# A change to a kernel

A Trainium2 kernel in raw Bass. Each change is traced through the code before it is run; then its result is given, and at the end why.

## The inputs

The reference program's inputs, by name, type and shape:

~~~text
x: float32 [2, 512, 128]
ctx_1024: float32 [2, 32, 128]
mask_BxSxS2_bf0: bool [2, 512, 32]
mask_BxS2_bf0: bool [2, 32]
mask_Bx1xSxS2_if1: int32 [2, 1, 512, 32]
L0_attn_qkv_w: float32 [384, 128]
L0_attn_qkv_b: float32 [384]
L0_attn_proj_w: float32 [128, 128]
L0_attn_proj_b: float32 [128]
L0_xattn_Wq: float32 [128, 128]
L0_xattn_bq: float32 [128]
L0_xattn_Wk: float32 [128, 128]
L0_xattn_bk: float32 [128]
L0_xattn_Wv: float32 [128, 128]
L0_xattn_bv: float32 [128]
L0_xattn_Wo: float32 [128, 128]
L0_xattn_bo: float32 [128]
L0_ffn_w1: float32 [512, 128]
L0_ffn_b1: float32 [512]
L0_ffn_w2: float32 [128, 512]
L0_ffn_b2: float32 [128]
L1_attn_Wq: float32 [128, 128]
L1_attn_Wk: float32 [128, 128]
L1_attn_Wv: float32 [128, 128]
L1_attn_Wo: float32 [128, 128]
L1_attn_bo: float32 [128]
L1_xattn_Wv: float32 [128, 128]
L1_xattn_Wk: float32 [128, 128]
L1_xattn_Wq: float32 [128, 128]
L1_xattn_Wo: float32 [128, 128]
L1_xattn_bo: float32 [128]
L1_ffn_W1: float32 [512, 128]
L1_ffn_b1: float32 [512]
L1_ffn_W2: float32 [128, 512]
L1_ffn_b2: float32 [128]
~~~

## The kernel

This version passes the check below. Parts that the changes do not touch are left out, as marked.

~~~python
from contextlib import ExitStack
import numpy as np
import concourse.bass as bass
from concourse import mybir
from concourse.alu_op_type import AluOpType as ALU
F32 = mybir.dt.float32
BF16 = mybir.dt.bfloat16
U8 = mybir.dt.uint8
I32 = mybir.dt.int32
ACT = mybir.ActivationFunctionType
AX = mybir.AxisListType
RMAX = bass.bass_isa.ReduceOp.max
RADD = bass.bass_isa.ReduceOp.add
B, S, D, H, S2, F = 2, 512, 128, 16, 32, 512
HD = D // H
P = 128
NT = B * S // P
TB = S // P
# ... lines 19 to 24 stand in the diff
_c = 0
for _n, _w in (("qkv", 384), ("proj", D), ("xq0", D), ("xk0", D), ("xv0", D), ("xo0", D), ("aq", D), ("ak", D),
               ("av", D), ("ao", D), ("xq1", D), ("xk1", D), ("xv1", D), ("xo1", D)):
    W_AT[_n] = (_c, _c + _w)
# ... lines 29 to 31 left out
C_COLS = 4 + FC
R_AT = {}
_c = 0
for _n, _w in (("qkv_b", 384), ("xbv", D), ("res0", D), ("res1", D), ("res2", D), ("res3", D), ("res4", D), ("res5", D), ("g_b1", F)):
    R_AT[_n] = (_c, _c + _w)
    _c += _w
# ... lines 38 to 44 stand in the diff
K_COLS = _c
def constants():
    k = np.zeros((P, K_COLS), np.float32)
    p = np.arange(P)
    def put(name, a):
        k[:, K_AT[name][0]:K_AT[name][1]] = a.reshape(P, -1)
# ... lines 51 to 63 stand in the diff
    for j in range(4):
        v[:, j, :D] = (p[None, :] // HD == 4 * j + p[:, None] // S2)
        v[:, j, D:] = (np.arange(H)[None, :] == 4 * j + p[:, None] // S2)
# ... lines 67 to 72 stand in the diff
ITEMS = ([(1, 0, h) for h in range(H)] + [(p, b, h) for h in range(H) for p, b in ((2, 0), (1, 1))]
         + [(2, 1, h) for h in range(H)])
def build(nc, x, xT, wT, cols, rows, consts, ctxT, w1, w2, g1, g2, m0, m1, out):
    ctx = ExitStack()
    with ctx:
        def sb(name, shape, dt=F32):
            return ctx.enter_context(nc.sbuf_tensor(name, shape, dt))
        names = {}
        def sem(name):
            if name not in names:
# ... lines 83 to 88 stand in the diff
        C = sb("C", [P, C_COLS])
        R = sb("R", [P, R_COLS])
        K = sb("K", [P, K_COLS])
        XT = [sb(f"XT{i}", [P, T]) for i in range(2)]
        X = [sb(f"X{i}", [P, NT, D]) for i in range(2)]
# ... lines 94 to 96 left out
        mv = sb("mv", [P, NT, 2])
        rstd = sb("rstd", [P, NT])
        half = sb("half", [P, NT])
        varp = sb("varp", [P, NT])
        ATT = sb("ATT", [P, NT, D])
        ATTT = sb("ATTT", [P, T])
        identB = sb("identB", [P, P], BF16)
        causalB = sb("causalB", [P, P], BF16)
        causalTB = sb("causalTB", [P, P], BF16)
        repB = sb("repB", [S2, H * S2], BF16)
# ... lines 107 to 117 stand in the diff
        den = sb("den", [P, B, 2, TB * H])
        sums = sb("sums", [P, B, 2])
# ... lines 120 to 123 left out
        fa = sb("fa", [P, B, TB * H])
# ... lines 125 to 134 left out
        mraw0 = mwords[:, :].bitcast(U8)[:, 0:T]
        mpad = mwords[:, :].bitcast(U8)[:, T:T + B]
        padf = sb("padf", [S2, B])
        mraw1 = sb("mraw1", [S2, T], I32)
# ... lines 139 to 158 stand in the diff
        gsum = sb("gsum", [P, 2])
# ... lines 160 to 169 stand in the diff
        sc1 = sb("sc1", [P, FC])
        isc1 = sb("isc1", [P, FC])
# ... lines 172 to 179 left out
        def k(name):
            return K[:, K_AT[name][0]:K_AT[name][1]]
        def tile(t, n=P):
            return slice(t * n, (t + 1) * n)
        def heads(a):
            return a.unsqueeze(2).to_broadcast([P, a.shape[1], HD])
        def split(a, n):
            return a.rearrange("p (a b) -> p a b", b=n)
        block = ctx.enter_context(nc.Block())
        @block.sync
        def _(sp):
            sp.dma_start(XT[0][:, :], xT).then_inc(sem("xT_loaded"), 16)
            sp.dma_start(w("qkv"), wT[:, 0:384]).then_inc(sem("qkv_loaded"), 16)
            sp.dma_start(C[:, :], cols).then_inc(sem("cols_loaded"), 16)
            sp.dma_start(R[:, :], rows.partition_broadcast(P)).then_inc(sem("rows_loaded"), 16)
            sp.dma_start(K[:, :], consts).then_inc(sem("consts_loaded"), 16)
            sp.dma_start(X[0][:, :, :], x.rearrange("b (t p) d -> p (b t) d", p=P)).then_inc(sem("x_loaded"), 16)
            sp.dma_start(W[:, 384:W_COLS], wT[:, 384:W_COLS]).then_inc(sem("w_loaded"), 16)
            sp.dma_start(CT[:, :], ctxT).then_inc(sem("ctx_loaded"), 16)
            sp.dma_start(mwords[:, :], m0).then_inc(sem("m0_loaded"), 16)
            sp.dma_start(mraw1[:, :], m1).then_inc(sem("m1_loaded"), 16)
            for n, a in (("w1n", w1), ("w2n", w2), ("g1n", g1), ("g2n", g2)):
# ... lines 202 to 208 stand in the diff
        def _(pool):
            chain = [0]
            def step(ins):
                chain[0] += 1
                ins.then_inc(sem("pool_step"), 1)
# ... lines 214 to 220 stand in the diff
            nc.gpsimd.tensor_copy(identB[:, :], k("ident")).then_inc(sem("identB_ready"), 1)
            nc.gpsimd.tensor_copy(causalB[:, :], k("causal"))
            nc.gpsimd.tensor_copy(causalTB[:, :], k("causalT")).then_inc(sem("causal_ready"), 1)
            nc.gpsimd.tensor_copy(repB[:, :], k("rep")[0:S2, :]).then_inc(sem("rep_ready"), 1)
            pool.wait_ge(sem("rows_loaded"), 16)
            pool.wait_ge(sem("x_loaded"), 16)
            nc.gpsimd.tensor_tensor(XB[:, :, :], X[0][:, :, :], row("res0").unsqueeze(1).to_broadcast([P, NT, D]),
                                    ALU.add).then_inc(sem("xb_ready"), 1)
# ... lines 229 to 235 left out
            for b in range(B):
                sl = slice(b * S, (b + 1) * S)
                step(nc.gpsimd.tensor_scalar(mf[:, sl], mraw0[:, sl], padf[:, b:b + 1], NEG, ALU.add, ALU.mult))
            step(nc.gpsimd.tensor_copy(MB[:, 0, :], mf[:, :]))
            step(nc.gpsimd.tensor_scalar(mf[:, :], mraw1[:, :], 0.0, -1e20, ALU.is_equal, ALU.mult))
# ... lines 241 to 251 stand in the diff
            pool.wait_ge(sem("half_set"), 1)
            ln_pool(0)
# ... lines 254 to 256 left out
                nc.gpsimd.partition_all_reduce(gall[:, n:n + 1], gsum[:, n:n + 1], P, RADD).then_inc(sem("gall_ready"), 1)
            pool.wait_ge(sem("xmax_ready"), 1)
# ... lines 259 to 293 stand in the diff
                nc.scalar.activation(xk[:, n, :], ps[:, 7, n * 64:n * 64 + 64], ACT.Identity,
                                     bias=C[:, 3:4] if n == 0 else 0.0).then_inc(sem("xk_ready"), 1)
# ... lines 296 to 301 left out
            for b in range(B):
                act.wait_ge(sem("qkv_biased"), TB * (b + 1))
                sl = QKV[:, b * TB:(b + 1) * TB, 0:2 * D]
                nc.scalar.activation(sl, sl, ACT.Sigmoid).then_inc(sem("fqk_tok"), 1)
            act.wait_ge(sem("eps_set"), 1)
            for b in range(B):
                act.wait_ge(sem("con_psum"), b + 1)
                nc.scalar.activation(fa[:, b, :], ps[:, b, 0:TB * H], ACT.Sigmoid,
                                     bias=eps1[:, 0:1]).then_inc(sem("alloc_ready"), 1)
# ... lines 311 to 318 left out
            for n in range(FC * B):
                j, b = n // B, n % B
                act.wait_ge(sem("fh_psum"), n + 1)
                nc.scalar.activation(HH[:, j * T + b * S:j * T + (b + 1) * S], bank(n % 4), ACT.Relu,
# ... lines 323 to 336 stand in the diff
                    at = 3 * (n % 2)
                    nc.scalar.activation(PE_[:, done % 2, :], ps[:, at:at + 3, :].rearrange("p a b -> p (a b)")[:, 0:HEADW],
                                         ACT.Exp, scale=SCALE).then_inc(sem("aexp_ready"), 1)
# ... lines 340 to 345 left out
            nc.scalar.copy(XQT[:, :], bank(4).bitcast(BF16)).then_inc(sem("gxT_ready"), 1)
            for t in range(NT + 1):
                if t < NT:
                    act.wait_ge(sem("gh_biased"), t + 1)
                    sl = HH[:, t * F:(t + 1) * F]
                    nc.scalar.activation(sl, sl, ACT.Gelu).then_inc(sem("gh_ready"), 1)
                if t >= 1:
# ... lines 353 to 356 left out
                    nc.scalar.copy(HQT[:, u % 2, :], bank(4 + u % 2).bitcast(BF16)[:, 0:F]).then_inc(sem("ghT_ready"), 1)
        @block.vector
        def _(dve):
            chain = [0]
            def step(ins):
                chain[0] += 1
                ins.then_inc(sem("dve_step"), 1)
                dve.wait_ge(sem("dve_step"), chain[0])
            def layer_norm(l, residual):
                dst = X[(l + 1) % 2]
                for b in range(B):
                    for t in range(b * TB, (b + 1) * TB):
                        residual(t)
# ... lines 370 to 407 stand in the diff
                    step(nc.vector.tensor_reduce(wam[:, at:at + FC], split(WN[n][:, :], D), AX.X, ALU.max,
                                                 apply_absolute_value=True))
                    c = FC
# ... lines 411 to 415 left out
                for j in range(c):
                    sl = slice(j * F // c, (j + 1) * F // c)
                    step(nc.vector.tensor_scalar(wtmp[:, sl], WN[n][:, sl], winv[:, at + j:at + j + 1], ROUND, ALU.mult, ALU.add))
                nc.vector.tensor_scalar(WQ[n][:, :], wtmp[:, :], ROUND, None, ALU.subtract).then_inc(sem(n + "_quantised"), 1)
# ... lines 420 to 427 left out
            for n in range(2):
                for b in range(B):
                    dve.wait_ge(sem("xv_psum"), 2 * B)
                    src = ps[:, 6, tile(2 * n + b)]
# ... lines 432 to 439 left out
            for t in range(NT):
                dve.wait_ge(sem("qkv_psum"), t + 1)
                nc.vector.tensor_tensor(QKV[:, t, :], ps[:, 4 + t % 4, 0:3 * D], row("qkv_b"), ALU.add).then_inc(sem("qkv_biased"), 1)
            for b in range(B):
                dve.wait_ge(sem("fqk_ready"), b + 1)
                sl = slice(b * S, (b + 1) * S)
                nc.vector.tensor_scalar(QE[:, sl], QT[:, sl], 1e-6, None, ALU.add)
                nc.vector.tensor_scalar(KE[:, sl], KT[:, sl], 1e-6, None, ALU.add)
                nc.vector.tensor_scalar(wden[:, b, 0, :], k("head16"), ksum[:, b:b + 1], None, ALU.mult)
                step(nc.vector.tensor_scalar(wden[:, b, 1, :], k("head16"), qsum[:, b:b + 1], None, ALU.mult))
                nc.vector.scalar_tensor_tensor(wden[:, b, :, :], k("head16").unsqueeze(1).to_broadcast([P, 2, H]), 1e-6,
                                               wden[:, b, :, :], ALU.mult, ALU.add).then_inc(sem("wden_ready"), 1)
# ... lines 452 to 458 left out
                    step(nc.vector.tensor_tensor(wcon[:, b, a, :], ps[:, 2 + b, tile(a, H)], k("head16"), ALU.mult))
                    step(nc.vector.tensor_reduce(sums[:, b, a:a + 1], wcon[:, b, a, :], AX.X, ALU.add))
                    step(nc.vector.tensor_scalar(sums[:, b, a:a + 1], sums[:, b, a:a + 1], 1e-6, None, ALU.add))
                    last = nc.vector.tensor_scalar(wcon[:, b, a, :], k("head16"), sums[:, b, a:a + 1], None, ALU.mult)
# ... lines 463 to 475 left out
            for b in range(B):
                dve.wait_ge(sem("kv_psum"), b + 1)
                nc.vector.tensor_tensor(kvm[:, b, :], ps[:, 4 + b, 0:D], k("headblk"), ALU.mult).then_inc(sem("kvm_ready"), 1)
                step(nc.vector.reciprocal(zr[:, b, :], ps[:, 4 + b, D:D + H]))
                dve.wait_ge(sem("alloc_ready"), b + 1)
                step(nc.vector.scalar_tensor_tensor(fa[:, b, :], fa[:, b, :], float(S), den[:, b, 0, :], ALU.mult, ALU.mult))
                step(nc.vector.tensor_tensor(split(fa[:, b, :], H), split(fa[:, b, :], H),
                                             zr[:, b, :].unsqueeze(1).to_broadcast([P, TB, H]), ALU.mult))
# ... lines 484 to 490 stand in the diff
            quantise_int8("w1n", True, 0)
            quantise_int8("w2n", False, FC)
            for n, g in enumerate(("g1n", "g2n")):
# ... lines 494 to 496 left out
            for n, g in enumerate(("g1n", "g2n")):
# ... lines 498 to 500 left out
                step(nc.vector.tensor_scalar(wtmp[:, :], WN[g][:, :], winv[:, 5 + n:6 + n], 1.0, ALU.mult, ALU.min))
                step(nc.vector.tensor_scalar(wtmp[:, :], wtmp[:, :], -1.0, ROUND, ALU.max, ALU.add))
                step(nc.vector.tensor_scalar(WQ[g][:, :], wtmp[:, :], ROUND, None, ALU.subtract))
                nc.vector.tensor_copy(WQ[g][:, 0:2], WQ[g][:, 0:2]).then_inc(sem(g + "_quantised"), 1)
# ... lines 505 to 519 stand in the diff
            step(nc.vector.tensor_scalar(bq1[:, :], bq1[:, :], ROUND, ROUND, ALU.add, ALU.subtract))
            nc.vector.tensor_tensor(bq1[:, :], bq1[:, :], sc1[:, :], ALU.mult).then_inc(sem("f1_scales"), 1)
            for n in range(FC * B):
# ... lines 523 to 531 left out
            for j in range(FC):
                sl = slice(j * T, (j + 1) * T)
                step(nc.vector.tensor_scalar(HH[:, sl], HH[:, sl], fs[:, 7:8], ROUND, ALU.mult, ALU.add))
                nc.vector.tensor_scalar(HQ[:, sl], HH[:, sl], ROUND, 255.0, ALU.subtract, ALU.min).then_inc(sem("hq_ready"), 1)
# ... lines 536 to 539 left out
            step(nc.vector.tensor_scalar(brow[:, :], brow[:, :], ROUND, ROUND, ALU.add, ALU.subtract))
# ... lines 541 to 579 stand in the diff
            cross(4, 1)
            layer_norm(4, attn_residual(4, 4))
# ... lines 582 to 588 stand in the diff
            step(nc.vector.tensor_scalar(tsc[:, 0, :], tsc[:, 0, :], ws[:, 5:6], None, ALU.mult))
            for t in range(NT):
                last = nc.vector.tensor_scalar(xqf[:, tile(t)], X[1][:, t, :], tsc[:, 1, t:t + 1], ROUND, ALU.mult, ALU.add)
            step(last)
            nc.vector.tensor_scalar(XQ[:, :], xqf[:, :], ROUND, 127.0, ALU.subtract, ALU.min).then_inc(sem("gx_ready"), 1)
            for t in range(NT + 1):
                if t < NT:
                    dve.wait_ge(sem("gh_psum"), t + 1)
                    nc.vector.scalar_tensor_tensor(HH[:, t * F:(t + 1) * F], bank(t % 4), tsc[:, 0, t:t + 1], row("g_b1"),
                                                   ALU.mult, ALU.add).then_inc(sem("gh_biased"), 1)
# ... lines 599 to 616 left out
        def _(pe):
            mm = nc.tensor.matmul
            def project(dst, name, src, b):
# ... lines 620 to 669 stand in the diff
                mm(ps[:, 7, n * 64:n * 64 + 64], w(f"xk{n}"), CT[:, :], start=True, stop=True).then_inc(sem("xk_psum"), 1)
# ... lines 671 to 683 left out
            for t in range(NT):
                if t >= 4:
                    pe.wait_ge(sem("qkv_biased"), t - 3)
                mm(ps[:, 4 + t % 4, 0:3 * D], XT[0][:, tile(t)], w("qkv"), start=True, stop=True).then_inc(sem("qkv_psum"), 1)
# ... lines 688 to 710 left out
            pe.wait_ge(sem("qkv_biased"), NT)
# ... lines 712 to 734 left out
            for n, g in enumerate(("w1n", "w2n", "g1n", "g2n")):
                pe.wait_ge(sem(g + "_quantised"), 1)
                for j in range(FC):
# ... lines 738 to 744 stand in the diff
                    pe.wait_ge(sem("fh_ready"), n - 3)
                mm(bank(n % 4), WQT["w1n"][:, tile(j)], XQT[:, b * S:(b + 1) * S], start=True, stop=True).then_inc(sem("fh_psum"), 1)
            mm(ps[:, 4, 0:D], ws[:, FC:FC + 1].to_broadcast([P, P]), k("ident"), start=True, stop=True).then_inc(sem("srow_psum"), 1)
            pe.wait_ge(sem("hq_ready"), FC)
            for b in range(B):
                for i in range(TB):
                    t = b * TB + i
# ... lines 752 to 768 stand in the diff
            count = {1: 0, 2: 0}
            freed = []
            pending = []
            def weigh(b, h, c):
                pe.wait_ge(sem("aexp_ready"), c + 1)
                for i in range(TB):
                    o = ps[:, 6 + i // 2, ((i % 2) * H + h) * (HD + 1):((i % 2) * H + h + 1) * (HD + 1)]
                    for kt in range(i + 1):
                        at = COL2[kt] + (i - kt) * P
                        last = mm(o, PE_[:, c % 2, at:at + P], VA[:, b * TB + kt, h, :], start=(kt == 0), stop=(kt == i))
                last.then_inc(sem("pv_done"), 1)
            for n, (pas, b, h) in enumerate(ITEMS):
                if pas == 2 and h == 0:
# ... lines 782 to 812 stand in the diff
                freed.append(("max_ready" if pas == 1 else "aexp_ready", count[pas]))
# ... lines 814 to 828 left out
            for t in range(NT + 2):
                if t < NT:
                    if t >= 4:
                        pe.wait_ge(sem("gh_biased"), t - 3)
                    mm(bank(t % 4), XQT[:, tile(t)], WQT["g1n"][:, :], start=True, stop=True).then_inc(sem("gh_psum"), 1)
# ... lines 834 to 846 left out
                        last = mm(bank(6 + u // TB)[:, tile(u % TB)], HQT[:, u % 2, tile(j)], WQT["g2n"][:, tile(j)],
                                  start=(j == 0), stop=(j == FC - 1))
# ... lines 849 to 883 left out
~~~

## The check

Each version is built for the chip and then run in the instruction-level simulator with its race detector on. The run must end, and the outputs must be finite and agree with the reference within bounds. A version can fail by a data race, a semaphore race, a deadlock, NaN or inf, wrong values, a read of memory that it has not written, or a refusal by the build. The simulator fills memory that was never written with NaN and refuses most reads of bytes that still belong to an earlier tile.

## Change 1, to the kernel above

~~~diff
--- before.py
+++ after.py
@@ -19,6 +19,7 @@
 T = B * S
 FC = F // P
 SCALE = 1.0 / float(np.sqrt(HD))
+ATTN = {0: 0, 1: 1, 3: 2, 4: 3}
 ROUND = 1.5 * 2.0 ** 23
 NEG = -1e30
 W_AT = {}
@@ -38,7 +39,7 @@
 R_COLS = _c
 K_AT = {}
 _c = 0
-for _n, _w in (("ident", P), ("headblk", P), ("head16", H), ("group", 4), ("causal", P), ("causalT", P), ("sel", 4 * P),
+for _n, _w in (("ident", P), ("headblk", P), ("head16", H), ("pairmask", 2), ("causal", P), ("causalT", P),
                ("blkK", H * S2), ("blkV", 4 * (D + H)), ("rep", H * S2)):
     K_AT[_n] = (_c, _c + _w)
     _c += _w
@@ -51,13 +52,10 @@
     put("ident", np.eye(P))
     put("headblk", (p[:, None] // HD == p[None, :] // HD))
     put("head16", (p[:, None] // HD == np.arange(H)[None, :]))
-    put("group", (p[:, None] // HD % 4 == np.arange(4)[None, :]))
+    put("pairmask", (p[:, None] // HD % 2 == np.arange(2)[None, :])
+        & ((p[:, None] < 16 * PRODUCTS) | ((p[:, None] // 16 == PRODUCTS) & (p[:, None] % HD < 3))))
     put("causal", np.where(p[None, :] > p[:, None], NEG, 0.0))
     put("causalT", np.where(p[:, None] > p[None, :], NEG, 0.0))
-    sel = np.zeros((P, 4, P))
-    for g in range(4):
-        sel[g::32, g, :] = 1.0
-    put("sel", sel)
     hk = np.arange(H * S2)
     put("blkK", (p[:, None] // HD == hk[None, :] // S2))
     v = np.zeros((P, 4, D + H))
@@ -67,6 +65,11 @@
     put("blkV", v)
     put("rep", np.where(p[:, None] < S2, p[:, None] == hk[None, :] % S2, 0.0))
     return k
+PRODUCTS = 6
+STACKS = ((0, 3, 0, 0), (3, 2, 0, 1), (5, 1, 0, 2))
+PAIRS = H // 2
+ROWS1 = 16 * PRODUCTS
+ROWS2 = ROWS1 + 16
 COL1 = {3: 0, 2: 512, 0: 896, 1: 1024}
 COL2 = {0: 0, 1: 512, 3: 896, 2: 1024}
 HEADW = 1280
@@ -83,6 +86,7 @@
                 names[name] = ctx.enter_context(nc.semaphore(name))
             return names[name]
         ps = ctx.enter_context(nc.psum_tensor("ps", [P, 8, 512], F32))
+        bounce = nc.dram_tensor("bounce", (2, B, P, 3, S), BF16, kind="Internal").ap()
         def bank(n):
             return ps[:, n, :]
         W = sb("W", [P, W_COLS])
@@ -107,11 +111,25 @@
         eps1 = sb("eps1", [P, 1])
         HH = sb("HH", [P, FC * T])
         QKV = HH[:, 0:NT * 3 * D].rearrange("p (t c) -> p t c", t=NT)
-        KG = HH[:, :].rearrange("p (g n) -> p g n", g=4)
+        KS = HH[:, :].bitcast(BF16).rearrange("p (h n) -> p h n", h=PAIRS)
+        scratch = sb("scratch", [P, 3 * T])
+        KT, QE, KE = (scratch[:, i * T:(i + 1) * T] for i in range(3))
+        SS = scratch[:, 0:T].rearrange("p (a h k) -> p a h k", a=2, h=H)
+        PP = scratch[:, T:2 * T].rearrange("p (a n) -> p a n", a=2)
+        PT = scratch[:, 2 * T:3 * T].rearrange("p (a n) -> p a n", a=2)
+        parts = scratch[:, :].bitcast(BF16).rearrange("p (a c n) -> p a c n", a=2, c=3)
+        QC, KC = parts[:, 0], parts[:, 1]
+        KUall = [sb(f"KU{u}", [P, PAIRS * T], BF16) for u in range(2)]
+        KU = [a[:, :].rearrange("p (h n) -> p h n", h=PAIRS) for a in KUall]
+        HQ = KUall[0][:, 0:FC * T]
+        XQ = KUall[0][:, 4 * T:5 * T]
+        XQT = KUall[0][:, 5 * T:6 * T]
+        xqf = KUall[0][:, 6 * T:8 * T].bitcast(F32)
+        WNAMES = ("w1n", "w2n", "g1n", "g2n")
+        WN = {n: KUall[1][:, 2 * F * i:2 * F * (i + 1)].bitcast(F32) for i, n in enumerate(WNAMES)}
+        WQ = {n: KUall[1][:, F * (8 + i):F * (9 + i)] for i, n in enumerate(WNAMES)}
+        wtmp = KUall[1][:, 12 * F:14 * F].bitcast(F32)
         QT = sb("QT", [P, T])
-        KT = sb("KT", [P, T])
-        QE = sb("QE", [P, T])
-        KE = sb("KE", [P, T])
         qsum = sb("qsum", [P, B])
         ksum = sb("ksum", [P, B])
         wden = sb("wden", [P, B, 2, H])
@@ -139,20 +157,17 @@
         mf = sb("mf", [S2, T])
         MB = sb("MB", [S2, 2, T], BF16)
         xmax = sb("xmax", [P, NT, H])
-        SS = sb("SS", [P, 2, H, S2])
-        PP = sb("PP", [P, 2, H * S2])
-        PT = sb("PT", [P, 2, H * S2])
         xz = sb("xz", [P, 2, H])
         xv = sb("xv", [P, 2, H])
         VA = sb("VA", [P, NT, H, HD + 1])
-        negm = sb("negm", [P, NT, P])
-        negmT = sb("negmT", [P, T])
+        rest = sb("rest", [P, 2, S])
+        QS = sb("QS", [P, PAIRS, T], BF16)
+        negm = sb("negm", [P, NT, H])
+        nrest = sb("nrest", [P, 2, TB * H])
+        NS = sb("NS", [P, NT, H, HD], BF16)
         PE_ = sb("PE_", [P, 2, HEADW])
         rz = sb("rz", [P, TB * H])
-        WN = {n: sb(n, [P, F]) for n in ("w1n", "w2n", "g1n", "g2n")}
-        WQ = {n: sb(n + "q", [P, F], BF16) for n in WN}
         WQT = {n: sb(n + "t", [P, F], BF16) for n in WN}
-        wtmp = sb("wtmp", [P, F])
         wam = sb("wam", [P, 8])
         ws = sb("ws", [P, 8])
         winv = sb("winv", [P, 8])
@@ -160,10 +175,6 @@
         gall = sb("gall", [P, 2])
         fs = sb("fs", [P, 16])
         fall = sb("fall", [P, 2])
-        xqf = sb("xqf", [P, T])
-        XQ = sb("XQ", [P, T], BF16)
-        XQT = sb("XQT", [P, T], BF16)
-        HQ = sb("HQ", [P, FC * T], BF16)
         HQT = sb("HQT", [P, 2, F], BF16)
         hmax = sb("hmax", [P, 8])
         bq1 = sb("bq1", [P, FC])
@@ -202,7 +213,21 @@
                 src = a.rearrange("(j p) d -> p j d", p=P) if a.shape[0] == F else a
                 dst = split(WN[n][:, :], D) if a.shape[0] == F else WN[n][:, :]
                 sp.dma_start(dst, src).then_inc(sem(n + "_loaded"), 16)
-            sp.wait_ge(sem("ln5_applied"), NT)
+            sp.wait_ge(sem("ks_ones"), 1)
+            for b in range(B):
+                sl = slice(b * S, (b + 1) * S)
+                for n, (name, src, dst) in enumerate((("q", QC, QS), ("k", KC, KS))):
+                    sp.wait_ge(sem(f"{name}_split"), b + 1)
+                    sp.dma_start(bounce[n, b, :, :, :], src[:, :, sl]).then_inc(sem(f"{name}_out{b}"), 16)
+                for n, (name, src, dst) in enumerate((("q", QC, QS), ("k", KC, KS))):
+                    sp.wait_ge(sem(f"{name}_out{b}"), 16)
+                    stored = bounce[n, b, :, :, :].rearrange("(h r) c n -> c r h n", r=16)
+                    for at, count, part_q, part_k in STACKS:
+                        for i in range(count):
+                            part = part_q + i if n == 0 else part_k
+                            sp.dma_start(dst[16 * (at + i):16 * (at + i) + 16, :, sl], stored[part, :, :, :]
+                                         ).then_inc(sem(f"{name}_stacked{b}"), 16)
+            sp.wait_ge(sem("ln_applied"), NT * 5 + NT)
             sp.dma_start(out.rearrange("b (t p) d -> p (b t) d", p=P), X[0][:, :, :]).then_inc(sem("stored"), 16)
             sp.wait_ge(sem("stored"), 16)
         @block.gpsimd
@@ -214,7 +239,7 @@
                 pool.wait_ge(sem("pool_step"), chain[0])
             nc.gpsimd.memset(half[:, :], -0.5).then_inc(sem("half_set"), 1)
             nc.gpsimd.memset(ones[:, :], 1.0).then_inc(sem("ones_set"), 1)
-            nc.gpsimd.memset(negm[:, :, :], 0.0).then_inc(sem("negm_cleared"), 1)
+            nc.gpsimd.memset(NS[:, :, :, :], 0.0).then_inc(sem("ns_cleared"), 1)
             nc.gpsimd.memset(eps1[:, :], 1e-6).then_inc(sem("eps_set"), 1)
             nc.gpsimd.memset(VA[:, :, :, HD:HD + 1], 1.0).then_inc(sem("va_ones"), 1)
             pool.wait_ge(sem("consts_loaded"), 16)
@@ -241,11 +266,11 @@
             nc.gpsimd.tensor_copy(MB[:, 1, :], mf[:, :]).then_inc(sem("masks_ready"), 1)
             def ln_pool(l):
                 for b in range(B):
-                    pool.wait_ge(sem(f"ln{l}_var"), b + 1)
+                    pool.wait_ge(sem("ln_var"), B * l + b + 1)
                     sl = slice(b * TB, (b + 1) * TB)
-                    nc.gpsimd.tensor_tensor(rstd[:, sl], varp[:, sl], half[:, sl], ALU.pow).then_inc(sem(f"ln{l}_rstd"), 1)
+                    nc.gpsimd.tensor_tensor(rstd[:, sl], varp[:, sl], half[:, sl], ALU.pow).then_inc(sem("ln_rstd"), 1)
                 if l in (0, 2, 3, 4):
-                    pool.wait_ge(sem(f"ln{l}_applied"), NT)
+                    pool.wait_ge(sem("ln_applied"), NT * l + NT)
                     nc.gpsimd.tensor_tensor(XB[:, :, :], X[(l + 1) % 2][:, :, :],
                                             row(f"res{l + 1}").unsqueeze(1).to_broadcast([P, NT, D]),
                                             ALU.add).then_inc(sem("xb_ready"), 1)
@@ -259,35 +284,38 @@
             nc.gpsimd.partition_all_reduce(fall[:, 0:1], fs[:, 0:1], P, RMAX).then_inc(sem("xall_ready"), 1)
             pool.wait_ge(sem("hmax_ready"), 1)
             nc.gpsimd.partition_all_reduce(fall[:, 1:2], fs[:, 1:2], P, RMAX).then_inc(sem("hall_ready"), 1)
+            pool.wait_ge(sem("hq_ready"), FC)
+            nc.gpsimd.memset(KS[ROWS1:P, :, :], 1.0).then_inc(sem("ks_ones"), 1)
+            pool.wait_ge(sem("ks_ones"), 1)
             for l in range(2, 6):
                 ln_pool(l)
         @block.scalar
         def _(act):
             def xt_copy(l):
                 for b in range(B):
-                    act.wait_ge(sem(f"xT{l}_psum"), b + 1)
-                    nc.scalar.copy(XT[l % 2][:, b * S:(b + 1) * S], bank(4 + b)).then_inc(sem(f"xT{l}_ready"), 1)
+                    act.wait_ge(sem("xT_psum"), B * (l - 1) + b + 1)
+                    nc.scalar.copy(XT[l % 2][:, b * S:(b + 1) * S], bank(4 + b)).then_inc(sem("xT_ready"), 1)
             def att_copy(l):
                 for b in range(B):
-                    act.wait_ge(sem(f"attT{l}_psum"), b + 1)
-                    nc.scalar.copy(ATTT[:, b * S:(b + 1) * S], bank(4 + b)).then_inc(sem(f"attT{l}_ready"), 1)
+                    act.wait_ge(sem("attT_psum"), B * ATTN[l] + b + 1)
+                    nc.scalar.copy(ATTT[:, b * S:(b + 1) * S], bank(4 + b)).then_inc(sem("attT_ready"), 1)
             def cross(l, n):
                 if n == 0:
                     pass
                 for b in range(B):
-                    act.wait_ge(sem(f"xq{n}_psum"), b + 1)
+                    act.wait_ge(sem("xq_psum"), B * n + b + 1)
                     nc.scalar.activation(QT[:, b * S:(b + 1) * S], bank(b), ACT.Identity,
-                                         bias=C[:, 2:3] if n == 0 else 0.0).then_inc(sem(f"xq{n}_ready"), 1)
+                                         bias=C[:, 2:3] if n == 0 else 0.0).then_inc(sem("xq_ready"), 1)
                 for t in range(NT):
-                    act.wait_ge(sem(f"xs{n}_shifted"), t + 1)
+                    act.wait_ge(sem("xs_shifted"), NT * n + t + 1)
                     if t >= 2:
-                        act.wait_ge(sem(f"xp{n}_transposed"), t - 1)
+                        act.wait_ge(sem("xp_transposed"), NT * n + t - 1)
                     nc.scalar.activation(PP[:, t % 2, :], SS[:, t % 2, :, :].rearrange("p h k -> p (h k)"), ACT.Exp,
-                                         scale=SCALE).then_inc(sem(f"xp{n}_ready"), 1)
-                    act.wait_ge(sem(f"xp{n}_transposed"), t + 1)
+                                         scale=SCALE).then_inc(sem("xp_ready"), 1)
+                    act.wait_ge(sem("xp_transposed"), NT * n + t + 1)
                     if t >= 2:
-                        act.wait_ge(sem(f"xo{n}_psum"), t - 1)
-                    nc.scalar.copy(PT[:, t % 2, :], bank(2 + t % 2)).then_inc(sem(f"xpT{n}_ready"), 1)
+                        act.wait_ge(sem("xo_psum"), NT * n + t - 1)
+                    nc.scalar.copy(PT[:, t % 2, :], bank(2 + t % 2)).then_inc(sem("xpT_ready"), 1)
             act.wait_ge(sem("cols_loaded"), 16)
             for n in range(2):
                 act.wait_ge(sem("xk_psum"), 2)
@@ -323,14 +351,22 @@
                                      bias=bq1[:, j:j + 1], scale=sc1[:, j:j + 1]).then_inc(sem("fh_ready"), 1)
             xt_copy(3)
             for b in range(B):
-                act.wait_ge(sem("aq_psum"), b + 1)
-                nc.scalar.copy(QT[:, b * S:(b + 1) * S], bank(b)).then_inc(sem("aq_ready"), 1)
+                sl = slice(b * S, (b + 1) * S)
+                for n, (name, C3) in enumerate((("q", QC), ("k", KC))):
+                    act.wait_ge(sem(f"a{name}_psum"), b + 1)
+                    nc.scalar.copy(C3[:, 0, sl], bank(2 * n + b)).then_inc(sem(f"{name}_high"), 1)
+                for n, (name, C3) in enumerate((("q", QC), ("k", KC))):
+                    act.wait_ge(sem(f"{name}_rest"), b + 1)
+                    nc.scalar.copy(C3[:, 1, sl], rest[:, n, :]).then_inc(sem(f"{name}_middle"), 1)
             done = 0
             for n, (pas, b, h) in enumerate(ITEMS):
                 if pas == 2:
                     if h == 0:
-                        act.wait_ge(sem("negm_psum"), b + 1)
-                        nc.scalar.copy(negmT[:, b * S:(b + 1) * S], bank(6)).then_inc(sem("negmT_ready"), 1)
+                        for t in range(b * TB, (b + 1) * TB):
+                            act.wait_ge(sem("negm_psum"), t + 1)
+                            nc.scalar.copy(QS[ROWS1:ROWS2, :, tile(t)],
+                                           split(bank(6 + t % 2).bitcast(BF16), P)[ROWS1:ROWS2, :, :]
+                                           ).then_inc(sem("negmT_ready"), 1)
                     act.wait_ge(sem("sT_psum"), done + 1)
                     if done >= 2:
                         act.wait_ge(sem("pv_done"), done - 1)
@@ -370,38 +406,38 @@
                         step(nc.vector.bn_stats(stats[:, t, :], RES[:, t, :]))
                         step(nc.vector.bn_aggr(mv[:, t, :], stats[:, t, :]))
                     sl = slice(b * TB, (b + 1) * TB)
-                    nc.vector.tensor_scalar(varp[:, sl], mv[:, sl, 1], 1e-5, None, ALU.add).then_inc(sem(f"ln{l}_var"), 1)
-                for b in range(B):
-                    dve.wait_ge(sem(f"ln{l}_rstd"), b + 1)
+                    nc.vector.tensor_scalar(varp[:, sl], mv[:, sl, 1], 1e-5, None, ALU.add).then_inc(sem("ln_var"), 1)
+                for b in range(B):
+                    dve.wait_ge(sem("ln_rstd"), B * l + b + 1)
                     for t in range(b * TB, (b + 1) * TB):
                         nc.vector.tensor_scalar(dst[:, t, :], RES[:, t, :], mv[:, t, 0:1], rstd[:, t:t + 1],
-                                                ALU.subtract, ALU.mult).then_inc(sem(f"ln{l}_applied"), 1)
+                                                ALU.subtract, ALU.mult).then_inc(sem("ln_applied"), 1)
             def attn_residual(l, xb):
                 def residual(t):
-                    dve.wait_ge(sem(f"y{l}_psum"), t // TB + 1)
+                    dve.wait_ge(sem("y_psum"), B * l + t // TB + 1)
                     dve.wait_ge(sem("xb_ready"), xb)
                     step(nc.vector.tensor_tensor(RES[:, t, :], ps[:, 6 + t // TB, tile(t % TB)], XB[:, t, :], ALU.add))
                 return residual
             def cross(l, n):
                 for t in range(NT + 1):
                     if t < NT:
-                        dve.wait_ge(sem(f"xs{n}_psum"), t + 1)
+                        dve.wait_ge(sem("xs_psum"), NT * n + t + 1)
                         s3 = split(bank(t % 2), S2)
                         step(nc.vector.tensor_reduce(xmax[:, t, :], s3, AX.X, ALU.max))
                         if t >= 2:
-                            dve.wait_ge(sem(f"xp{n}_ready"), t - 1)
+                            dve.wait_ge(sem("xp_ready"), NT * n + t - 1)
                         nc.vector.tensor_tensor(SS[:, t % 2, :, :], s3, xmax[:, t, :].unsqueeze(2).to_broadcast([P, H, S2]),
-                                                ALU.subtract).then_inc(sem(f"xs{n}_shifted"), 1)
+                                                ALU.subtract).then_inc(sem("xs_shifted"), 1)
                     if t >= 1:
                         u = t - 1
-                        dve.wait_ge(sem(f"xo{n}_psum"), u + 1)
+                        dve.wait_ge(sem("xo_psum"), NT * n + u + 1)
                         o = bank(6 + u % 2)
                         step(nc.vector.reciprocal(xz[:, u % 2, :], o[:, D:D + H]))
                         if n == 0:
                             step(nc.vector.tensor_scalar(xv[:, u % 2, :], xmax[:, u, :], NEG / 2, None, ALU.is_gt))
                             step(nc.vector.tensor_tensor(xz[:, u % 2, :], xz[:, u % 2, :], xv[:, u % 2, :], ALU.mult))
                         nc.vector.tensor_tensor(split(ATT[:, u, :], HD), split(o[:, 0:D], HD), heads(xz[:, u % 2, :]),
-                                                ALU.mult).then_inc(sem(f"att{l}_ready"), 1)
+                                                ALU.mult).then_inc(sem("att_ready"), 1)
             def quantise_int8(n, by_chunk, at):
                 dve.wait_ge(sem(n + "_loaded"), 16)
                 if by_chunk:
@@ -484,7 +520,7 @@
             for b in range(B):
                 dve.wait_ge(sem("fo_psum"), b + 1)
                 nc.vector.tensor_tensor(ATT[:, b * TB:(b + 1) * TB, :].rearrange("p t (h d) -> p (t h) d", d=HD),
-                                        split(bank(b), HD), heads(fa[:, b, :]), ALU.mult).then_inc(sem("att0_ready"), TB)
+                                        split(bank(b), HD), heads(fa[:, b, :]), ALU.mult).then_inc(sem("att_ready"), TB)
             layer_norm(0, attn_residual(0, 1))
             cross(1, 0)
             layer_norm(1, attn_residual(1, 2))
@@ -505,15 +541,15 @@
             for n, g in enumerate(("w1n", "w2n", "g1n", "g2n")):
                 dve.wait_ge(sem("wT_psum"), n + 1)
                 nc.vector.tensor_copy(WQT[g][:, :], bank(n).bitcast(BF16)[:, 0:F]).then_inc(sem("wT_ready"), 1)
-            dve.wait_ge(sem("ln1_applied"), NT)
+            dve.wait_ge(sem("ln_applied"), NT * 1 + NT)
             step(nc.vector.tensor_reduce(fs[:, 0:1], X[0][:, :, :], AX.XY, ALU.max))
             nc.vector.tensor_copy(fs[:, 2:3], fs[:, 0:1]).then_inc(sem("xmax_ready"), 1)
             dve.wait_ge(sem("xall_ready"), 1)
             step(nc.vector.tensor_scalar(fs[:, 4:5], fall[:, 0:1], 1e-8, 1.0 / 255.0, ALU.max, ALU.mult))
             step(nc.vector.reciprocal(fs[:, 5:6], fs[:, 4:5]))
-            dve.wait_ge(sem("xT2_ready"), 2)
+            dve.wait_ge(sem("xT_ready"), B * 1 + 2)
             step(nc.vector.tensor_scalar(xqf[:, :], XT[0][:, :], fs[:, 5:6], 0.0, ALU.mult, ALU.max))
-            nc.vector.tensor_scalar(XQT[:, :], xqf[:, :], ROUND, ROUND, ALU.add, ALU.subtract).then_inc(sem("xq_ready"), 1)
+            nc.vector.tensor_scalar(XQT[:, :], xqf[:, :], ROUND, ROUND, ALU.add, ALU.subtract).then_inc(sem("xint_ready"), 1)
             step(nc.vector.tensor_scalar(sc1[:, :], ws[:, 0:FC], fs[:, 4:5], None, ALU.mult))
             step(nc.vector.reciprocal(isc1[:, :], sc1[:, :]))
             step(nc.vector.tensor_tensor(bq1[:, :], C[:, 4:4 + FC], isc1[:, :], ALU.mult))
@@ -541,39 +577,64 @@
             step(nc.vector.tensor_tensor(brow[:, :], brow[:, :], srow[:, :], ALU.mult))
             step(nc.vector.tensor_tensor(XB[:, :, :], X[0][:, :, :], brow[:, :].unsqueeze(1).to_broadcast([P, NT, D]), ALU.add))
             def ffn_residual(t):
-                dve.wait_ge(sem("y2_psum"), t // TB + 1)
+                dve.wait_ge(sem("y_psum"), B * 2 + t // TB + 1)
                 step(nc.vector.tensor_tensor(RES[:, t, :], ps[:, 6 + t // TB, tile(t % TB)], srow[:, :], ALU.mult))
                 step(nc.vector.tensor_tensor(RES[:, t, :], RES[:, t, :], XB[:, t, :], ALU.add))
             layer_norm(2, ffn_residual)
             for b in range(B):
-                dve.wait_ge(sem("ak_psum"), b + 1)
-                for g in range(4):
-                    last = nc.vector.tensor_scalar(KG[:, g, b * S:(b + 1) * S], bank(2 + b), k("group")[:, g:g + 1], None, ALU.mult)
-                last.then_inc(sem("kg_ready"), 1)
+                sl = slice(b * S, (b + 1) * S)
+                for n, (name, C3) in enumerate((("q", QC), ("k", KC))):
+                    dve.wait_ge(sem(f"{name}_high"), b + 1)
+                    if b:
+                        dve.wait_ge(sem(f"{name}_split"), b)
+                    nc.vector.tensor_tensor(rest[:, n, :], bank(2 * n + b), C3[:, 0, sl], ALU.subtract
+                                            ).then_inc(sem(f"{name}_rest"), 1)
+                for n, (name, C3) in enumerate((("q", QC), ("k", KC))):
+                    dve.wait_ge(sem(f"{name}_middle"), b + 1)
+                    dve.wait_ge(sem(f"{name}_rest"), b + 1)
+                    nc.vector.tensor_tensor(C3[:, 2, sl], rest[:, n, :], C3[:, 1, sl], ALU.subtract
+                                            ).then_inc(sem(f"{name}_split"), 1)
             for b in range(B):
                 dve.wait_ge(sem("av_psum"), b + 1)
                 nc.vector.tensor_copy(VA[:, b * TB:(b + 1) * TB, :, 0:HD].rearrange("p t h d -> p (t h) d"),
                                       split(bank(6 + b), HD)).then_inc(sem("va_ready"), 1)
-            dve.wait_ge(sem("negm_cleared"), 1)
+            for b in range(B):
+                sl = slice(b * S, (b + 1) * S)
+                dve.wait_ge(sem(f"k_stacked{b}"), 16 * PRODUCTS)
+                if b == 0:
+                    dve.wait_ge(sem("ks_ones"), 1)
+                for u in range(2):
+                    nc.vector.tensor_scalar(KU[u][:, :, sl], KS[:, :, sl], k("pairmask")[:, u:u + 1], None, ALU.mult
+                                            ).then_inc(sem("ku_ready"), 1)
+            dve.wait_ge(sem("ns_cleared"), 1)
             done = 0
+            def split_maxima(b):
+                dve.wait_ge(sem("max_ready"), H * (b + 1))
+                m = negm[:, b * TB:(b + 1) * TB, :].rearrange("p t h -> p (t h)")
+                parts = [NS[:, b * TB:(b + 1) * TB, :, c].rearrange("p t h -> p (t h)") for c in range(3)]
+                step(nc.vector.tensor_copy(parts[0], m))
+                step(nc.vector.tensor_tensor(nrest[:, 0, :], m, parts[0], ALU.subtract))
+                step(nc.vector.tensor_copy(parts[1], nrest[:, 0, :]))
+                nc.vector.tensor_tensor(parts[2], nrest[:, 0, :], parts[1], ALU.subtract).then_inc(sem("ns_ready"), 1)
             def pv_out(b):
                 dve.wait_ge(sem("pv_done"), H * (b + 1))
                 for i in range(TB):
                     o = ps[:, 6 + i // 2, (i % 2) * H * (HD + 1):(i % 2 + 1) * H * (HD + 1)].rearrange("p (h e) -> p h e", e=HD + 1)
                     step(nc.vector.reciprocal(rz[:, tile(i, H)], o[:, :, HD]))
                     nc.vector.tensor_tensor(split(ATT[:, b * TB + i, :], HD), o[:, :, 0:HD], heads(rz[:, tile(i, H)]),
-                                            ALU.mult).then_inc(sem("att3_ready"), 1)
+                                            ALU.mult).then_inc(sem("att_ready"), 1)
             for n, (pas, b, h) in enumerate(ITEMS):
                 if pas == 1:
                     dve.wait_ge(sem("s_psum"), done + 1)
                     at = 3 * (n % 2)
                     flat = ps[:, at:at + 3, :].rearrange("p a b -> p (a b)")
-                    c = 32 * (h // 4) + h % 4
                     for i in range(TB):
-                        last = nc.vector.tensor_reduce(negm[:, b * TB + i, c:c + 1], flat[:, COL1[i]:COL1[i] + P * (i + 1)],
+                        last = nc.vector.tensor_reduce(negm[:, b * TB + i, h:h + 1], flat[:, COL1[i]:COL1[i] + P * (i + 1)],
                                                        AX.X, ALU.max, negate=True)
                     last.then_inc(sem("max_ready"), 1)
                     done += 1
+                    if h == H - 1:
+                        split_maxima(b)
             pv_out(0)
             pv_out(1)
             layer_norm(3, attn_residual(3, 3))
@@ -582,7 +643,7 @@
             def token_scales(amax, a, ws_at):
                 n = amax.shape[1]
                 return n
-            dve.wait_ge(sem("ln4_applied"), NT)
+            dve.wait_ge(sem("ln_applied"), NT * 4 + NT)
             step(nc.vector.tensor_reduce(tsc[:, 0, :], X[1][:, :, :], AX.X, ALU.max, apply_absolute_value=True))
             step(nc.vector.tensor_scalar(tsc[:, 0, :], tsc[:, 0, :], 1e-5, 1.0 / 127.0, ALU.max, ALU.mult))
             step(nc.vector.reciprocal(tsc[:, 1, :], tsc[:, 0, :]))
@@ -620,50 +681,50 @@
                 return mm(dst, w(name), src[:, b * S:(b + 1) * S], start=True, stop=True)
             def attention_tail(l, name):
                 for b in range(B):
-                    pe.wait_ge(sem(f"att{l}_ready"), TB * (b + 1))
+                    pe.wait_ge(sem("att_ready"), NT * ATTN[l] + TB * (b + 1))
                     for i in range(TB):
                         last = nc.tensor.transpose(bank(4 + b)[:, tile(i)], ATT[:, b * TB + i, :], k("ident"))
-                    last.then_inc(sem(f"attT{l}_psum"), 1)
-                for b in range(B):
-                    pe.wait_ge(sem(f"attT{l}_ready"), b + 1)
+                    last.then_inc(sem("attT_psum"), 1)
+                for b in range(B):
+                    pe.wait_ge(sem("attT_ready"), B * ATTN[l] + b + 1)
                     for i in range(TB):
                         last = mm(bank(6 + b)[:, tile(i)], ATTT[:, tile(b * TB + i)], w(name), start=True, stop=True)
-                    last.then_inc(sem(f"y{l}_psum"), 1)
+                    last.then_inc(sem("y_psum"), 1)
             def transpose_x(l):
                 for b in range(B):
-                    pe.wait_ge(sem(f"ln{l - 1}_applied"), TB * (b + 1))
+                    pe.wait_ge(sem("ln_applied"), NT * (l - 1) + TB * (b + 1))
                     for i in range(TB):
                         last = nc.tensor.transpose(bank(4 + b)[:, tile(i)], X[l % 2][:, b * TB + i, :], k("ident"))
-                    last.then_inc(sem(f"xT{l}_psum"), 1)
+                    last.then_inc(sem("xT_psum"), 1)
             def cross(l, n):
                 for b in range(B):
-                    pe.wait_ge(sem(f"xT{l}_ready"), b + 1)
-                    project(bank(b), f"xq{n}", XT[l % 2], b).then_inc(sem(f"xq{n}_psum"), 1)
-                pe.wait_ge(sem(f"xq{n}_ready"), B)
+                    pe.wait_ge(sem("xT_ready"), B * (l - 1) + b + 1)
+                    project(bank(b), f"xq{n}", XT[l % 2], b).then_inc(sem("xq_psum"), 1)
+                pe.wait_ge(sem("xq_ready"), B * n + B)
                 for t in range(NT + 2):
                     if t < NT:
                         if t >= 2:
-                            pe.wait_ge(sem(f"xs{n}_shifted"), t - 1)
+                            pe.wait_ge(sem("xs_shifted"), NT * n + t - 1)
                         mm(bank(t % 2), QT[:, tile(t)], KB[:, n, t // TB, :, :].rearrange("p h k -> p (h k)"),
                            start=True, stop=False)
-                        mm(bank(t % 2), MB[:, n, tile(t)], repB[:, :], start=False, stop=True).then_inc(sem(f"xs{n}_psum"), 1)
+                        mm(bank(t % 2), MB[:, n, tile(t)], repB[:, :], start=False, stop=True).then_inc(sem("xs_psum"), 1)
                     if 1 <= t <= NT:
                         u = t - 1
-                        pe.wait_ge(sem(f"xp{n}_ready"), u + 1)
+                        pe.wait_ge(sem("xp_ready"), NT * n + u + 1)
                         if u >= 2:
-                            pe.wait_ge(sem(f"xpT{n}_ready"), u - 1)
+                            pe.wait_ge(sem("xpT_ready"), NT * n + u - 1)
                         for j in range(4):
                             last = nc.tensor.transpose(bank(2 + u % 2)[:, tile(j)], PP[:, u % 2, tile(j)], k("ident"))
-                        last.then_inc(sem(f"xp{n}_transposed"), 1)
+                        last.then_inc(sem("xp_transposed"), 1)
                     if t >= 2:
                         u = t - 2
-                        pe.wait_ge(sem(f"xpT{n}_ready"), u + 1)
+                        pe.wait_ge(sem("xpT_ready"), NT * n + u + 1)
                         if u >= 2:
-                            pe.wait_ge(sem(f"att{l}_ready"), u - 1)
+                            pe.wait_ge(sem("att_ready"), NT * ATTN[l] + u - 1)
                         for j in range(4):
                             last = mm(bank(6 + u % 2)[:, 0:D + H], PT[:, u % 2, tile(j)], VB[:, n, u // TB, j, :],
                                       start=(j == 0), stop=(j == 3))
-                        last.then_inc(sem(f"xo{n}_psum"), 1)
+                        last.then_inc(sem("xo_psum"), 1)
             pe.wait_ge(sem("w_loaded"), 16)
             pe.wait_ge(sem("ctx_loaded"), 16)
             for n in range(2):
@@ -738,7 +799,7 @@
                     last = nc.tensor.transpose(bank(n).bitcast(BF16)[:, tile(j)], WQ[g][:, tile(j)], identB[:, :])
                 last.then_inc(sem("wT_psum"), 1)
             pe.wait_ge(sem("wT_ready"), 4)
-            pe.wait_ge(sem("xq_ready"), 1)
+            pe.wait_ge(sem("xint_ready"), 1)
             for n in range(FC * B):
                 j, b = n // B, n % B
                 if n >= 4:
@@ -752,17 +813,17 @@
                     for j in range(FC):
                         last = mm(bank(6 + b)[:, tile(i)], HQ[:, j * T + t * P:j * T + (t + 1) * P], WQT["w2n"][:, tile(j)],
                                   start=(j == 0), stop=(j == FC - 1))
-                last.then_inc(sem("y2_psum"), 1)
+                last.then_inc(sem("y_psum"), 1)
             transpose_x(3)
             for b in range(B):
-                pe.wait_ge(sem("xT3_ready"), b + 1)
+                pe.wait_ge(sem("xT_ready"), B * 2 + b + 1)
                 project(bank(b), "aq", XT[1], b).then_inc(sem("aq_psum"), 1)
                 project(bank(2 + b), "ak", XT[1], b).then_inc(sem("ak_psum"), 1)
                 for i in range(TB):
                     last = mm(bank(6 + b)[:, tile(i)], XT[1][:, tile(b * TB + i)], w("av"), start=True, stop=True)
                 last.then_inc(sem("av_psum"), 1)
-            pe.wait_ge(sem("aq_ready"), B)
-            pe.wait_ge(sem("kg_ready"), B)
+            pe.wait_ge(sem("q_rest"), B)
+            pe.wait_ge(sem("k_rest"), B)
             pe.wait_ge(sem("va_ready"), B)
             pe.wait_ge(sem("va_ones"), 1)
             pe.wait_ge(sem("causal_ready"), 1)
@@ -782,31 +843,36 @@
                     if b == 1:
                         while pending:
                             weigh(*pending.pop(0))
-                    pe.wait_ge(sem("max_ready"), H * (b + 1))
+                    pe.wait_ge(sem("ns_ready"), b + 1)
                     if b == 1:
-                        pe.wait_ge(sem("att3_ready"), TB)
-                    for i in range(TB):
-                        last = nc.tensor.transpose(bank(6)[:, tile(i)], negm[:, b * TB + i, :], k("ident"))
-                    last.then_inc(sem("negm_psum"), 1)
-                    pe.wait_ge(sem("negmT_ready"), b + 1)
+                        pe.wait_ge(sem("att_ready"), NT * 2 + TB)
+                    for t in range(b * TB, (b + 1) * TB):
+                        if t >= b * TB + 2:
+                            pe.wait_ge(sem("negmT_ready"), t - 1)
+                        for r in range(PAIRS):
+                            last = nc.tensor.transpose(split(bank(6 + t % 2).bitcast(BF16), P)[ROWS1:ROWS2, r, :],
+                                                       NS[:, t, 2 * r:2 * r + 2, :].rearrange("p u c -> p (u c)"), identB[:, :])
+                        last.then_inc(sem("negm_psum"), 1)
+                    pe.wait_ge(sem("negmT_ready"), TB * (b + 1))
+                if pas == 1 and h == 0:
+                    pe.wait_ge(sem(f"q_stacked{b}"), 16 * PRODUCTS)
+                    pe.wait_ge(sem("ku_ready"), 2 * (b + 1))
                 if n >= 2:
                     pe.wait_ge(sem(freed[n - 2][0]), freed[n - 2][1])
-                g, j = h % 4, h // 4
-                rows4 = slice(32 * j, 32 * j + 32)
+                r, u = h // 2, h % 2
                 at = 3 * (n % 2)
                 flat = ps[:, at:at + 3, :].rearrange("p a b -> p (a b)")
                 t0 = b * TB
                 for i in ((3, 2, 0, 1) if pas == 1 else (0, 1, 3, 2)):
                     if pas == 1:
                         o = flat[:, COL1[i]:COL1[i] + P * (i + 1)]
-                        mm(o, QT[rows4, tile(t0 + i)], KG[rows4, g, t0 * P:(t0 + i + 1) * P], start=True, stop=True)
+                        mm(o, QS[0:ROWS1, r, tile(t0 + i)], KU[u][0:ROWS1, r, t0 * P:(t0 + i + 1) * P], start=True, stop=True)
                         last = mm(o[:, i * P:(i + 1) * P], identB[:, :], causalB[:, :], start=False, stop=True,
                                   skip_group_check=True)
                     else:
                         o = flat[:, COL2[i]:COL2[i] + P * (TB - i)]
                         q = slice((t0 + i) * P, (t0 + TB) * P)
-                        mm(o, KG[rows4, g, tile(t0 + i)], QT[rows4, q], start=True, stop=False)
-                        mm(o, k("sel")[rows4, tile(g)], negmT[rows4, q], start=False, stop=True)
+                        mm(o, KU[u][0:ROWS2, r, tile(t0 + i)], QS[0:ROWS2, r, q], start=True, stop=True)
                         last = mm(o[:, 0:P], identB[:, :], causalTB[:, :], start=False, stop=True, skip_group_check=True)
                 last.then_inc(sem("s_psum" if pas == 1 else "sT_psum"), 1)
                 count[pas] += 1
~~~

### Trace

1. Hunks in order.
- Constants: `ATTN`; `pairmask` (2 columns) replaces `group` and `sel`; `PRODUCTS`=6, `STACKS`, `PAIRS`=8, `ROWS1`=96, `ROWS2`=112.
- A DRAM tensor `bounce` (2, B, P, 3, S).
- Overlays: `KS` on `HH`. `KT/QE/KE`, `SS/PP/PT` and `QC/KC` on `scratch`. `HQ/XQ/XQT/xqf` on `KUall[0]`. `WN/WQ/wtmp` on `KUall[1]`.
- New `rest`, `QS`, `nrest`, `NS`; smaller `negm`.
- SP: bounce stores and stacking loads. Pool: `ns_cleared`, `ks_ones`.
- Per-layer semaphores become cumulative on ACT, DVE, PE, pool and SP; `xq_ready` of the FFN becomes `xint_ready`.
- ACT/DVE: three-way split of q and k; DVE: masked `KU`, `split_maxima`. PE: bf16 stacked scores, and maxima transposed into banks 6 and 7 at partitions 96 to 111.

2. Overlay shapes. `scratch` holds 3T fp32, 3072 words. `SS` is 2·16·32 = 1024 = T, and `PP` and `PT` are T each. As bf16 it is 6T = 2·3·T, which fits `parts`. `HH` is 4096 fp32, or 8192 bf16 = 8·1024, which fits `KS`. `KUall[0]` is 8T: `HQ` 0 to 4T, `XQ` to 5T, `XQT` to 6T, `xqf` 6T to 8T, which is T fp32. `KUall[1]` is 16F: `WN` 0 to 8F, `WQ` 8F to 12F, `wtmp` 12F to 14F. No overlap inside a phase.

3. Space. Removed: 12 (KT, QE, KE) + 12 (SS, PP, PT) + 8 (negm, negmT) + 14 (WN, WQ, wtmp) + 16 (xqf, XQ, XQT, HQ) + 2 (constants), 64 KiB per partition. Added: 12 + 32 + 4 + 16 + 0.5 + 0.5 + 2, 67 KiB. Growth is about 3 KiB. The passing total cannot be formed because declarations are left out.

4. Cumulative counts. `att_ready`: layer 0 adds TB twice, 8; cross 1 adds 8, to 16; `pv_out` twice adds 8, to 24; cross 4 adds 8. `NT * ATTN[l]` gives 0, 8, 16, 24, matching. `y_psum`: 2 per layer, FFN included, so `B * 2` and `B * l` match. `xT_psum`: l = 1 to 4 with base `B * (l - 1)`. In cross n=1 at t=2, `NT * n + t - 1` = 9, meaning item 0 of the second cross. Each of these semaphores has one producing engine and rises in program order, so no foreign increment can satisfy a wait early. The final `ln_applied` wait is 48 = 6·8.

5. Does `xq_ready` still collide with the FFN? ACT alone increments it, 2 per cross; DVE now increments `xint_ready`, and PE waits on `xint_ready` before the fh matmuls. Separate.

6. `KS` over `HH`. The last reader of `HH` in the FFN is the `HQ` instruction carrying `hq_ready`, 4 times. Pool waits `hq_ready` at FC = 4, then memsets `KS[96:128]`. SP waits `ks_ones` before any stacking write into rows 0 to 95. Pool reaches that wait after `hall_ready`, which precedes hq on DVE, so no cycle arises; `ln_pool(2)` comes after it and needs nothing earlier. `HH` is reused at `gh_biased` by DVE, after DVE's own `KU` reads.

7. `KU` over the weights and `HQ`. DVE writes `KU` after `layer_norm(2, ...)`, which waited on `y_psum`; PE's reads of `HQ` and `XQT` precede those increments. PE's `WQ` reads precede `wT_psum`, waited on by DVE. Later `XQ` overwrites part of `KU[0]`: DVE has by then waited on `pv_done` 32, after every score matmul. Ordered.

8. `scratch` reuse. ACT writes `QC` after `aq_psum`, which follows PE's last `PT` read and DVE's layer norms. Cross 4 writes `SS` and `PT` over `QC/KC`: could a bounce store still be reading? DVE waited on `k_stacked1`. SP issues those loads only after waiting `q_out1` and `k_out1`, so both stores have landed; ACT's `PP` writes follow `xs_shifted`.

9. The split. For b=0: ACT copies part 0 (`q_high`=1); DVE subtracts into `rest` (`q_rest`=1); ACT copies part 1; DVE waits `q_middle` 1 and `q_rest` 1, then writes part 2 (`q_split`=1). For b=1 the overwrite of `rest` waits `split` ≥ 1, which follows ACT's read of it. ACT and DVE read each PSUM bank in turn through `_high`. PE waits both `_rest` at 2 before the score loop reuses banks 0 to 3.

10. DMA. Full counts matter: the Trainium skill, on DMA: Bandwidth & Descriptors, says that only the complete increment means all data has landed. `q_out{b}` is one DMA, 16; stacks are 3+2+1 = 6 DMAs, 96 = 16·`PRODUCTS`, and every waiter asks for 96, so no partial count is trusted. Source `"(h r) c n -> c r h n"` gives [16, 8, 512], as does `dst[16*(at+i):..., :, sl]`; the partition is dim 0. Products are q0k0, q1k0, q2k0, q0k1, q1k1, q0k2; the omitted ones are about 2^-24 or less of the product.

11. Masks. Row 16·s + 8u + d holds head 2r+u. `pairmask` keeps p//8 % 2 == u for p < 96. Rows 96 to 98 are kept for u=0, 104 to 106 for u=1; rows 112 to 127 are zero. `KS` there is 1.0, so no NaN is multiplied. `PRODUCTS` is defined below `constants()` but read only when it is called.

12. `split_maxima(b)` runs when h = 15 of pass 1. `max_ready` is then 16 or 32, so the self-wait passes. The merge of t and h in `NS[..., c]` has strides 128 and 8, with 16·8 = 128: uniform step 8. `step` separates each dependent pair; `ns_cleared` orders the memset. `ns_ready` reaches 1, then 2.

13. Transposes. [128, 16] into [16, 128] bf16 at partitions 96 to 111; bank as bf16 is 1024 = 8·128. Is partition 96 legal as output? TensorE: Matmul & The Clock Gate in the Trainium skill allows output starts at 0, 32, 64 and 96. Input and output are both bf16. PSUM — Partial Sum Buffer warns that such transposes write in pairs; unit step and 128 columns keep pairs aligned.

14. Banks 6 and 7. b=0: `va_ready` 2 covers both. t=2 waits `negmT_ready` 1, meaning copy 0 of bank 6 done; t=3 waits 2. b=1: pending weighs are flushed, and `att_ready` 20 = 16+4 means `pv_out(0)` has read both banks; t=6 waits 5, copy 4 done. Then `negmT_ready` 8 precedes weigh. DVE finishes all pass-1 items before `pv_out(0)`, and no pass-1 item follows PE's b=1 wait, so no deadlock.

15. Score operands. Pass 1 waits `q_stacked{b}` 96 and `ku_ready` 2 or 4. Pass 2 reads `QS` rows 96 to 111, written by ACT for all four tiles. K is 96 or 112 from partition 0, with up to 512 output columns within one bank. A later `start=True` in a shared bank clears bits only after the earlier region is complete. The added −max sits in the same matmul, bf16 on both sides.

16. No fault found. The riskiest access is the reuse of `HH` as `KS` by the DMA writes, closed by `pool.wait_ge(sem("hq_ready"), FC)` followed by `sp.wait_ge(sem("ks_ones"), 1)`. Residual doubt rests on the unseen space total and on builder acceptance of the bf16-to-fp32 views. The forecast is a pass.

Verdict before the run: it passes the check (chance of passing: 77 in 100).

### Result

The version passed the check.

## Why change 1 passed

A near version failed with a data race:

~~~text
RaceCondition: Serialization hazard (Pool instruction with Q7 core 0 writing SBUF partitions 96-111 then Pool instruction with Q7 core 6 writing SBUF partitions 96-111): the earlier instruction is Pool instruction #34 and engine Pool is only synchronized with Pool instructions through #33 when the current instruction issues; two Q7 cores both reading, or both writing, the same 16 SBUF partitions at the same time can corrupt data and hang the Pool engine (seen on trn2 hardware). Make the Pool engine wait for the earlier instruction's completion before it issues the current one.
Earlier instruction:
[cut]
~~~

From that version to this one:

~~~diff
--- before.py
+++ after.py
@@ -286,5 +286,6 @@
             nc.gpsimd.partition_all_reduce(fall[:, 1:2], fs[:, 1:2], P, RMAX).then_inc(sem("hall_ready"), 1)
             pool.wait_ge(sem("hq_ready"), FC)
-            nc.gpsimd.memset(KS[96:P, :, :], 1.0).then_inc(sem("ks_ones"), 1)
+            nc.gpsimd.memset(KS[ROWS1:P, :, :], 1.0).then_inc(sem("ks_ones"), 1)
+            pool.wait_ge(sem("ks_ones"), 1)
             for l in range(2, 6):
                 ln_pool(l)
~~~

The fragile place is Pool's new memset into `KS[ROWS1:P, :, :]`. It starts at partition 96, and the Q7 cores of a Pool compute instruction are counted from the start partition of its operand, so core 0 writes partitions 96-111. The next Pool instruction is the `ALU.pow` into `rstd` in `ln_pool(2)`; it starts at partition 0, so its core 6 writes 96-111.

The rule comes from the message: two Q7 cores both reading, or both writing, the same 16 SBUF partitions at the same time can corrupt data and hang the Pool engine, so Pool must wait for the earlier instruction. The two buffers differ; the clash is over partitions. The GPSIMD page of the Trainium skill adds that consecutive Pool instructions are no barrier between cores.

In this version `pool.wait_ge(sem("ks_ones"), 1)` directly after the memset supplies that wait. `ln_pool`'s own wait on `ln_var` follows from `hq_ready`, not from the memset's completion. The near version lacks the wait, and its message names core 0 and then core 6 on 96-111 with Pool synchronized only through #33. The message's second instruction is cut, so the `pow` is the likely partner. `ROWS1` equals 96, so the changed slice alters nothing.

The semaphore has no other increment, so the value 1 means that the memset has completed.

On a chip. No chip run of this version is shown, and a pass in the simulator leaves that open.

The trace in hindsight. The pass was forecast without its deciding reason. Step 6 treats the memset and `ks_ones` only as order for `HH` and SP; it never considers Pool's own wait on `ks_ones` or the Q7 cores of the next Pool instruction, and step 16 names the `HH` reuse as the riskiest access.

The figures of step 3 hold. `WN` is 8 KiB, `WQ` 4 and `wtmp` 2, so 14 stands, `xqf`, `XQ`, `XQT` and `HQ` are 4+2+2+8 = 16, and `group` and `sel` are 516 words against 2 for `pairmask`; the 64 total holds. The added items, 12+32+4+16+0.5+0.5+2, sum to 67, so the growth of about 3 KiB holds too.

The result settles the doubts about space and the bf16 views.

To carry over. When a Pool instruction is added on an operand that starts above partition 0, map its Q7 cores from that start and check that a wait for its completion or an explicit drain on Pool stands before a later Pool instruction in which a different core reads the same 16 partitions that it reads, or writes the same 16 that it writes.
